# A change to a kernel

A Trainium2 kernel in raw Bass. Each change is traced through the code before it is run; then its result is given, and at the end why.

## The inputs

From the reference program:

~~~python
kernel_name = 'mk_seq_postln_d2_jaxref_r8_50f977'
~~~

The reference program's inputs, by name, type and shape:

~~~text
L0_attn_x: float32 [8, 512, 128]
L0_attn_Wq: float32 [128, 128]
L0_attn_Wm: float32 [128, 128]
L0_attn_W1: float32 [128, 256]
L0_attn_W2: float32 [256, 128]
L0_attn_g1: float32 [128]
L0_attn_b1: float32 [128]
L0_attn_g2: float32 [128]
L0_attn_b2: float32 [128]
L0_ffn_router_w: float32 [64, 128]
L0_ffn_w_gate: float32 [64, 128, 96]
L0_ffn_w_up: float32 [64, 128, 96]
L0_ffn_w_down: float32 [64, 96, 128]
L0_ffn_ws_gate_up: float32 [128, 192]
L0_ffn_ws_down: float32 [96, 128]
L1_attn_ln_w: float32 [128]
L1_attn_ln_b: float32 [128]
L1_attn_Wh: float32 [128, 512]
L1_attn_bh: float32 [512]
L1_attn_Wqk: float32 [128, 128]
L1_attn_bqk: float32 [128]
L1_attn_qk_w: float32 [4, 128]
L1_attn_qk_b: float32 [4, 128]
L1_attn_rel_table: float32 [32]
L1_attn_Wout: float32 [256, 128]
L1_attn_bout: float32 [128]
L1_ffn_Wg: float32 [8, 128]
L1_ffn_W1: float32 [8, 512, 128]
L1_ffn_b1: float32 [8, 512]
L1_ffn_Wo: float32 [128, 256]
L1_ffn_bo: float32 [128]
~~~

## The kernel

This version passes the check below. Parts that the changes do not touch are left out, as marked.

~~~python
import numpy as np
import concourse.bass as bass
from concourse import mybir
from contextlib import ExitStack
F32 = mybir.dt.float32
F32R = mybir.dt.float32r
I32 = mybir.dt.int32
U32 = mybir.dt.uint32
ALU = mybir.AluOpType
ACT = mybir.ActivationFunctionType
AX = mybir.AxisListType
P = 128
B, L, D = 8, 512, 128
T = B * L
NT = L // P
PAIRS = B // 2
EPS = 1e-5
H0, DH = 8, 16
ATTN_EPS = 1e-6
E0, K0N, F0, CAP = 64, 8, 96, 64
EP = E0 // 2
EP_EARLY = 12
ROW = D + E0
NKEY = T * K0N
NEG = -3.0e38
STRUCK = 3.0e38
G, HID, QK = 32, 256, 128
BIAS_SCALE = float(QK) ** 0.5
NBUCKET, MAXDIST = 32, 128
E1, H1 = 8, 256
MASKED = -1e30
NROWS = 5 + 4 + 4 + E1 + 4 * E1
AT = dict(zT=0, out=2, gate=2, y4=3, quads=3, gate2=3, v=4, outb=5, sim=6, off=7, av=8, w=9, x3=11, x3T=12, lg=13, y=6, z=11)
GATING = {13: (0, 1), 14: (2, 3, 4), 15: (5, 6, 7, 8)}
GATING_NEXT = {0: ((9, 10), (11,)), 1: ((12, 13), (14,))}
GATE_STEPS = 15
WEIGH = {2: 0, 3: 1, 5: 2, 7: 3, 9: 4, 11: 5, 13: 6, 15: 7}
def bcast_last(ap, n):
    shape = list(ap.shape) + [n]
    return ap.unsqueeze(len(shape) - 1).broadcast_to(shape)
def bcast_mid(ap, n):
    return ap.unsqueeze(1).broadcast_to([ap.shape[0], n, ap.shape[1]])
# ... lines 43 to 57 left out
def first(f):
    return isinstance(f, int) and f == 0
class StageC:
# ... lines 61 to 63 left out
        def k(name, shape, dt=F32):
            keep[name] = sb("c_" + name, shape, dt)
# ... lines 66 to 83 left out
        self.setup_cols = sem("c_setup_cols")
# ... lines 85 to 87 left out
        def k(name, shape, dt=F32):
            b[name] = sb("c_" + name, shape, dt)
# ... lines 90 to 113 left out
    def setup_sync(self, sp):
        k, i = self.k, self.inputs
        r = k["rows"]
        loads = [(r[0:1, :], i["ln_w"].unsqueeze(0)), (r[1:2, :], i["ln_b"].unsqueeze(0)),
                 (r[2:4, :], i["bh"][HID:2 * HID].rearrange("(h p) -> h p", p=P)), (r[4:5, :], i["bqk"].unsqueeze(0)),
                 (r[5:9, :], i["qk_w"]), (r[9:13, :], i["qk_b"]), (r[13:21, :], i["Wg"]),
                 (r[21:53, :], i["b1e"].rearrange("e (c p) -> (e c) p", p=P)),
                 (k["whqk"][:, 0:2 * HID], i["Wh"]), (k["whqk"][:, 2 * HID:], i["Wqk"]),
                 (k["bh_row"][:, :], i["bh"][0:HID].unsqueeze(0)), (k["rel"][:, 0:NBUCKET], i["rel_table"].unsqueeze(0)),
                 (k["wout"][:, :, :], i["Wout"].rearrange("(h p) d -> p h d", p=P)), (k["wo"][:, :], i["Wo"]),
                 (k["bo16"][:, :], i["bo"].partition_broadcast(16))]
        loads += [(k["bout"][:, j, :], i["bout"].unsqueeze(0)) for j in range(NT)]
        assert len(loads) == self.n_loads
        for dst, src in loads:
            sp.dma_start(dst, src).then_inc(self.setup_loaded, 16)
    def setup_sync_skew(self, sp):
        k, G2 = self.k, 2 * G - 1
        sp.wait_ge(self.setup_pool, self.pool_ext)
        for j in range(G):
            sp.dma_start(self.skew[j:j + 1, :], k["ext"][0:1, 0:G2]).then_inc(self.setup_skew, 16)
        sp.wait_ge(self.setup_skew, 16 * G)
        src = bass.AP(tensor=self.skew.tensor, offset=G - 1, ap=[[G2 - 1, G], [1, G]])
        for q in range(P // G):
            sp.dma_start(k["biasT"][q * G:(q + 1) * G, q * G:(q + 1) * G], src).then_inc(self.setup_skew, 16)
# ... lines 138 to 140 left out
        def chain(ins):
            c[0] += 1
            ins.then_inc(self.setup_pool, 1)
            pool.wait_ge(self.setup_pool, c[0])
# ... lines 145 to 172 left out
        self.pool_chain = chain
        self.pool_c = c
    def setup_pool_late(self, pool):
        g, k, chain = self.nc.gpsimd, self.k, self.pool_chain
        pool.wait_ge(self.act_setup, 2)
        cols = k["cols"]
        chain(g.tensor_scalar(k["whqk"][:, :], k["whqk"][:, :], cols[:, 0:1], None, ALU.mult))
        chain(g.tensor_copy(k["wh_hi"][:, :], k["whqk"][:, :]))
        chain(g.tensor_tensor(k["wh_lo"][:, :], k["whqk"][:, :], k["wh_hi"][:, :].bitcast(F32), ALU.subtract))
        chain(g.tensor_tensor(k["bcols"][:, :], k["bcols"][:, :], cols[:, 2:5], ALU.add))
        g.tensor_scalar(k["quadw"][:, :], cols[:, 5:7], 1.0 / G, None, ALU.mult)
        g.tensor_scalar(k["quadb"][:, :], cols[:, 9:11], 1.0 / G, None, ALU.mult)
        chain(g.tensor_copy(k["vb_hi"][:, :], k["vb"][:, :]))
        chain(g.tensor_tensor(k["vb_lo"][:, :], k["vb"][:, :], k["vb_hi"][:, :].bitcast(F32), ALU.subtract))
        chain(g.tensor_copy(k["wg_hi"][:, :], cols[:, 13:21]))
        chain(g.tensor_tensor(k["wg_lo"][:, :], cols[:, 13:21], k["wg_hi"][:, :].bitcast(F32), ALU.subtract))
        pool.wait_ge(self.setup_skew, 16 * (G + P // G))
        chain(g.affine_select(out=k["biasT"][:, :], in_=k["biasT"][:, :], compare_op=ALU.is_ge, fill=MASKED, base=0,
                              pattern=[[1, P]], channel_multiplier=-1))
        self.pool_done = self.pool_c[0]
    def setup_pe(self, pe):
        t, k, bank = self.nc.tensor, self.k, self.bank
        pe.wait_ge(self.setup_loaded, 16 * self.n_loads)
        pe.wait_ge(self.setup_pool, self.pool_consts)
        t.transpose(bank[3][:, 0:NROWS], k["rows"][:, :], self.ident[0:NROWS, 0:NROWS])
        for h in range(2):
            ins = t.transpose(bank[3][:, 128 + h * D:128 + (h + 1) * D], k["wo"][:, h * P:(h + 1) * P], self.ident[:, :])
        ins.then_inc(self.setup_cols, 1)
        pe.wait_ge(self.act_setup, 1)
        lnb = k["cols"][:, 1:2]
        t.matmul(bank[7][0:1, 0:HID], lnb, k["whqk"][:, 0:HID], start=True, stop=False)
        t.matmul(bank[7][0:1, 0:HID], k["one11"][:, :], k["bh_row"][:, :], start=False, stop=True)
        for c in range(3):
            ins = t.matmul(bank[3][:, c:c + 1], k["whqk"][:, HID + c * P:HID + (c + 1) * P], lnb, start=True, stop=True)
        ins.then_inc(self.setup_cols, 1)
    def setup_act(self, act):
        a, k, bank = self.nc.scalar, self.k, self.bank
        act.wait_ge(self.setup_cols, 1)
        a.copy(k["cols"][:, :], bank[3][:, 0:NROWS])
        a.copy(k["woT"][:, :, :], bank[3][:, 128:128 + 2 * D].rearrange("p (h d) -> p h d", h=2)).then_inc(self.act_setup, 1)
        act.wait_ge(self.setup_cols, 2)
        a.copy(k["vb"][:, :], bank[7][0:1, 0:HID])
        a.copy(k["bcols"][:, :], bank[3][:, 0:3]).then_inc(self.act_setup, 1)
    @staticmethod
    def bodies(eng, body):
        body(eng, 0, 1, r=0)
        body(eng, 1, 0, r=1, a=0)
        body(eng, 0, 1, r=2, a=1, f=0)
        with eng.Fori(0, (B - 4) // 2) as i:
            k = 2 * i
            body(eng, 1, 0, r=k + 3, a=k + 2, f=k + 1, t=k)
            body(eng, 0, 1, r=k + 4, a=k + 3, f=k + 2, t=k + 1)
        body(eng, 1, 0, r=B - 1, a=B - 2, f=B - 3, t=B - 4)
        body(eng, 0, 1, a=B - 1, f=B - 2, t=B - 3)
        body(eng, 1, 0, f=B - 1, t=B - 2)
        body(eng, 0, 1, t=B - 1)
    def sync(self, sp):
        b, s = self.b, self.s
        sp.wait_ge(self.rows_scattered, 16 * EP)
        self.load_contrib(sp, 0)
        for q in range(4):
            if q >= 2:
                sp.wait_ge(s["w1_mm"], 2 * (q - 1))
            dst = b[f"g{q % 2}"][:, :, :].rearrange("p h l -> p (h l)").rearrange("p (n d) -> p n d", d=D)
            sp.dma_start(dst, self.inputs["W1e"][2 * q:2 * q + 2].rearrange("e (c p) d -> p (e c) d", p=P)).then_inc(self.w1_loaded[q % 2], 16)
        def body(sp, ur, ua, r=None, a=None, f=None, t=None):
            if r is not None and not (isinstance(r, int) and r == B - 1):
                sp.wait_ge(s["sum_step"], 3 * r + 3)
                self.load_contrib(sp, r + 1)
            if t is not None:
                sp.wait_ge(s["outb"], t + 1)
                self.store_out(sp, t, ua)
        self.bodies(sp, body)
        for u in range(2):
            sp.wait_ge(self.out_stored[u], 16 * (B // 2) + 16)
    def load_contrib(self, sp, r):
        src = self.contrib_view[r] if isinstance(r, int) else self.contrib_view[bass.ds(r, 1)].rearrange("o p j d -> (o p) j d")
        sp.dma_start(self.b["c"][:, :, :], src).then_inc(self.contrib_loaded, 16)
    def store_out(self, sp, f, u):
        dst = self.out_view[f] if isinstance(f, int) else self.out_view[bass.ds(f, 1)].rearrange("o p j d -> (o p) j d")
        sp.dma_start(dst, self.b[f"outb{u}"][:, :].rearrange("p (j d) -> p j d", d=D)).then_inc(self.out_stored[u], 16)
    def pool(self, pool):
        g, b, s, k = self.nc.gpsimd, self.b, self.s, self.k
        def rstd(name, n, step, at, done):
            var = b["mv_" + name][:, :].rearrange("p (j t) -> p j t", t=2)[:, :, 1]
            pool.wait_ge(s["mv_" + name], n)
            g.tensor_tensor(b["rs_" + name][:, :], var, k["eps"][:, :], ALU.add).then_inc(s[step], 1)
            pool.wait_ge(s[step], at)
            g.tensor_tensor(b["rs_" + name][:, :], b["rs_" + name][:, :], k["mhalf"][:, :], ALU.pow).then_inc(s[done], 1)
        def add_expert(f, uf, e):
            pool.wait_ge(s["gc"], 8 * f + (e + 1))
            if e >= 2:
                pool.wait_ge(s["acc"], 7 * f + (e - 1))
            acc = b[f"acc{uf}"][:, :, :]
            g.tensor_tensor(acc, acc, b[f"g{e % 2}"][:, :, :], ALU.add).then_inc(s["acc"], 1)
# ... lines 268 to 318 left out
    def act(self, act):
        a_, b, s, k, bank = self.nc.scalar, self.b, self.s, self.k, self.bank
        cols, SIG = k["cols"], ACT.Sigmoid
        X, Y, Z = bank[5], bank[6], bank[7]
# ... lines 323 to 325 left out
        def gate(a, step, src, bias=None):
            if step >= 2:
                act.wait_ge(s["prod5"], 5 * a + (step - 1))
            kw = {} if bias is None else {"bias": bias}
            a_.activation(b[f"sgt{step % 2}"][:, :], src[:, :], SIG, **kw).then_inc(s["sig5"], 1)
        def sig(f, kk):
            e, h = divmod(kk, 2)
            act.wait_ge(s["b_mm"], 16 * f + (kk + 1))
            if kk >= 2 or not first(f):
                act.wait_ge(s["g"], 16 * f + (kk - 1))
            col = 21 + 4 * e + 2 + h
            a_.activation(b[f"sg{kk % 2}"][:, :], bank[2 * (kk % 2)][:, :], SIG, bias=cols[:, col:col + 1]).then_inc(s["sig"], 1)
# ... lines 338 to 389 left out
    def dve(self, dve):
        v, b, s, k, bank = self.nc.vector, self.b, self.s, self.k, self.bank
        cols = k["cols"]
        X, Y, Z = bank[5], bank[6], bank[7]
# ... lines 394 to 399 left out
        def stats(name, src, n):
            st = b["st_" + name][:, :].rearrange("p (j t) -> p j t", t=6)
            mv = b["mv_" + name][:, :].rearrange("p (j t) -> p j t", t=2)
            for j in range(NT):
                ins = v.bn_stats(st[:, j, :], src[:, j * D:(j + 1) * D])
            ins.then_inc(s["st_" + name], 1)
            dve.wait_ge(s["st_" + name], n)
            v.memset(self.landing(), 0.0)
            for j in range(NT):
                ins = v.bn_aggr(mv[:, j, :], st[:, j, :])
            ins.then_inc(s["mv_" + name], 1)
        def norm(name, dst, src, rs, done):
            mv = b["mv_" + name][:, :].rearrange("p (j t) -> p j t", t=2)
            for j in range(NT):
                ins = v.tensor_scalar(dst[:, j * D:(j + 1) * D], src[:, j * D:(j + 1) * D], mv[:, j, 0:1], rs[:, j:j + 1], ALU.subtract, ALU.mult)
            if done is not None:
                ins.then_inc(done, 1)
        def prod(a, step, src, dst, bias=None):
            dve.wait_ge(s["sig5"], 5 * a + (step + 1))
            sg = b[f"sgt{step % 2}"][:, :]
            if bias is None:
                v.tensor_tensor(dst, src[:, :], sg, ALU.mult).then_inc(s["prod5"], 1)
            else:
                v.scalar_tensor_tensor(out=dst, in0=src[:, :], scalar=bias, in1=sg, op0=ALU.add, op1=ALU.mult).then_inc(s["prod5"], 1)
        def half(f, kk):
            e, h = divmod(kk, 2)
            dve.wait_ge(s["sig"], 16 * f + (kk + 1))
            dve.wait_ge(s["a_mm"], 16 * f + (kk + 1))
            if h == 0 and e >= 3:
                dve.wait_ge(s["acc"], 7 * f + (e - 2))
            if h == 0 and e < 2 and not first(f):
                dve.wait_ge(s["acc"], 7 * f + (e - 1))
            col = 21 + 4 * e + h
            v.scalar_tensor_tensor(out=b[f"g{e % 2}"][:, h, :], in0=bank[2 * (kk % 2) + 1][:, :], scalar=cols[:, col:col + 1],
                                   in1=b[f"sg{kk % 2}"][:, :], op0=ALU.add, op1=ALU.mult).then_inc(s["g"], 1)
        def weigh(f, uf, e):
            dve.wait_ge(s["g"], 16 * f + (2 * e + 2))
            dve.wait_ge(s["cb_mm"], 8 * f + (e + 1))
            dst = b[f"acc{uf}"] if e == 0 else b[f"g{e % 2}"]
            v.tensor_tensor(dst[:, :, :], b[f"g{e % 2}"][:, :, :], bcast_mid(bank[4][:, :], 2), ALU.mult).then_inc(s["gc"], 1)
        def gating(a, step):
            def t3(n):
                return b[n][:, :].rearrange("p (j e) -> p j e", e=E1)
# ... lines 443 to 556 left out
    def pe(self, pe):
        t, b, s, k, bank = self.nc.tensor, self.b, self.s, self.k, self.bank
        X, Y, Z = bank[5], bank[6], bank[7]
        ident = self.ident
        def split3(dst, w_hi, w_lo, x_hi, x_lo, start=True, stop=True):
            t.matmul(dst, w_hi, x_hi, start=start, stop=False)
            t.matmul(dst, w_hi, x_lo, start=False, stop=False)
            return t.matmul(dst, w_lo, x_hi, start=False, stop=stop)
# ... lines 565 to 577 left out
        def up(f, uf, kk):
            e, h = divmod(kk, 2)
            xh, xl = b[f"x3h{uf}"][:, :], b[f"x3l{uf}"][:, :]
            for part, o, done in (("b", H1, "b_mm"), ("a", 0, "a_mm")):
                if kk >= 2 or not first(f):
                    pe.wait_ge(s["sig" if part == "b" else "g"], 16 * f + (kk - 1))
                w = slice(o + h * P, o + (h + 1) * P)
                split3(bank[2 * (kk % 2) + (part == "a")][:, :], b["w1_hi"][:, e, w], b["w1_lo"][:, e, w], xh, xl).then_inc(s[done], 1)
        def spread(f, uf, e):
            if e == 0:
                pe.wait_ge(s["combT"], f + 1)
            if e > 0 or not first(f):
                pe.wait_ge(s["gc"], 8 * f + e)
            t.matmul(bank[4][:, :], k["sel"][:, e, :], b[f"combT{uf}"][:, :], start=True, stop=True).then_inc(s["cb_mm"], 1)
# ... lines 592 to 690 left out
def build(nc, x_in, Wq, Wm, W1, W2, g1, b1, g2, b2, router_w, w_gate, w_up, w_down, ws_gate_up, ws_down,
          ln_w, ln_b, Wh, bh, Wqk, bqk, qk_w, qk_b, rel_table, Wout, bout, Wg, W1e, b1e, Wo, bo, out):
    ctx = ExitStack()
    with ctx:
        def scope():
            return ExitStack()
        def sb(name, shape, dt=F32, where=ctx):
            return where.enter_context(nc.sbuf_tensor(name, shape, dt))
        def sem(name):
            return ctx.enter_context(nc.semaphore(name))
        table = nc.dram_tensor("token_rows", (T + 1, ROW), F32, kind="Internal").ap()
        contrib = nc.dram_tensor("routed_rows", (NKEY, D), F32, kind="Internal").ap()
        ident = sb("ident", [P, P])
        base_all = sb("base_all", [P, B, NT * D])
        landing_all = sb("landing", [P, 96])
        cells = iter(range(96))
        def landing():
            c = next(cells)
            return landing_all[:, c:c + 1]
        C = StageC(nc, sb, sem, None)
        AB = scope()
        x1T_all = sb("x1T_all", [P, T], where=AB)
        y_all = x1T_all
        rows_all = sb("rows_all", [P, EP * ROW], where=AB)
        ZCOLS = 4096
        zeros = rows_all[:, 0:ZCOLS]
        keyT = sb("keyT", [P, T // 2], where=AB)
        cand = sb("cand", [P, CAP], where=AB)
        both = sb("both", [E0, 2 * CAP], where=AB)
# ... lines 720 to 725 left out
        wsgu_sb = sb("wsgu_sb", [P, 2 * F0], where=AB)
        wsd_sb = sb("wsd_sb", [F0, D], where=AB)
# ... lines 728 to 730 left out
        A = scope()
# ... lines 732 to 746 left out
        S = []
# ... lines 748 to 764 left out
        bank = [ctx.enter_context(nc.psum_tensor(f"bank{k}", [P, 512], F32)) for k in range(8)]
# ... lines 766 to 771 left out
        s_ = {n: sem(n) for n in names}
        x_loaded = [sem(f"x_loaded{u}") for u in range(2)]
        xw_stored = [sem(f"xw_stored{u}") for u in range(2)]
        gathered = [sem(f"gathered{m}") for m in range(8)]
        x_view = x_in.rearrange("b (j p) d -> b p j d", p=P)
        table_view = table[0:T, :].rearrange("(b j p) r -> b p j r", j=NT, p=P)
        zero_view = contrib.rearrange("(n p f) d -> n p (f d)", p=P, f=ZCOLS // D)
        NZ = NKEY * D // (P * ZCOLS)
        def tiles(ap, w=D):
            return ap.rearrange("p (j d) -> p j d", d=w)
        def carve(k, cols, parts=P):
            return rows_all[0:parts, k * 512:k * 512 + cols]
        x1s = [carve(5 * u, 512) for u in range(2)]
        sgs = [carve(1 + 5 * u, 512, F0) for u in range(2)]
        sus = [carve(2 + 5 * u, 512, F0) for u in range(2)]
        shs = [carve(3 + 5 * u, 512, F0) for u in range(2)]
        yss = [carve(4 + 5 * u, 512) for u in range(2)]
        def late_early(pair):
            if pair < EP_EARLY:
                return wgu_e[:, 2 * pair:2 * pair + 2], wd_e[:, 2 * pair:2 * pair + 2]
            k = 2 * (pair - EP_EARLY)
            return wgu_l[:, k:k + 2], wd_l[:, k:k + 2]
        def expert_silu(act, m):
            act.wait_ge(s_["gu_mm"], m + 1)
            if m >= 2:
                act.wait_ge(s_["hexp_sb"], m - 1)
            nc.scalar.activation(sil[m % 2][:, :], bank[2 + m % 2][0:F0, 0:P], ACT.Silu).then_inc(s_["sil_sb"], 1)
        def expert_weigh(dve, m):
            dve.wait_ge(s_["y_mm"], m + 1)
            for h in range(2):
                part = slice(h * CAP, (h + 1) * CAP)
                w = rows_all[part, m * ROW + D + 2 * m + h:m * ROW + D + 2 * m + h + 1]
                ins = nc.vector.tensor_scalar(y_all[part, m * D:(m + 1) * D], bank[4 + m % 2][part, 0:D], w, None, ALU.mult)
            ins.then_inc(s_["y_sb"], 1)
        def expert_up(pe, m):
            wgu, _ = late_early(m)
            pe.wait_ge(s_["xgT_sb"], m + 1)
            if m >= 2:
                pe.wait_ge(s_["hexp_sb"], m - 1)
            for gu in range(2):
                for h in range(2):
                    ins = nc.tensor.matmul(bank[2 + m % 2][0:F0, gu * P + h * CAP:gu * P + (h + 1) * CAP], wgu[:, h, gu, :],
                                           xgT[m % 2][:, h * CAP:(h + 1) * CAP], start=True, stop=True)
            ins.then_inc(s_["gu_mm"], 1)
        def expert_down(pe, m):
            _, wd = late_early(m)
            pe.wait_ge(s_["hexp_sb"], m + 1)
            if m >= 2:
                pe.wait_ge(s_["y_sb"], m - 1)
            for h in range(2):
                ins = nc.tensor.matmul(bank[4 + m % 2][h * CAP:(h + 1) * CAP, 0:D], hexp[m % 2][:, h * CAP:(h + 1) * CAP], wd[:, h, :],
                                       start=True, stop=True)
            ins.then_inc(s_["y_mm"], 1)
        C.bank, C.ident, C.landing, C.base_all = bank, ident, landing, base_all
        C.rows_scattered, C.y_sb = s_["rows_scattered"], s_["y_sb"]
        C.skew = nc.dram_tensor("bias_rows", (G, 2 * G - 1), F32, kind="Internal").ap()
        C.contrib_view = contrib.rearrange("(b j p k) d -> b p j (k d)", j=NT, p=P, k=K0N)
        C.out_view = out.rearrange("b (j p) d -> b p j d", p=P)
        C.inputs = dict(Wq=Wq, ln_w=ln_w, ln_b=ln_b, Wh=Wh, bh=bh, Wqk=Wqk, bqk=bqk, qk_w=qk_w, qk_b=qk_b, rel_table=rel_table,
                        Wout=Wout, bout=bout, Wg=Wg, W1e=W1e, b1e=b1e, Wo=Wo, bo=bo)
        block = ctx.enter_context(nc.Block())
        @block.gpsimd
        def _(pool):
            g = nc.gpsimd
            count = [0]
            def chain(ins):
                count[0] += 1
                ins.then_inc(s_["pool_setup"], 1)
                pool.wait_ge(s_["pool_setup"], count[0])
# ... lines 841 to 853 left out
            for u in range(2):
                g.memset(tiles(S[u]["q"][:, :], D + 4)[:, :, D:D + 4], 1.0).then_inc(s_["consts_ready"], 1)
                g.iota(keyc[u][:, :], pattern=[[-K0N * P, NT], [0, E0]], base=NKEY + 1 - K0N * L * PAIRS * u, channel_multiplier=-K0N,
                       allow_small_or_imprecise_dtypes=True).then_inc(s_["consts_ready"], 1)
            g.memset(epsc[:, :], EPS)
            g.memset(mhalf[:, :], -0.5).then_inc(s_["consts_ready"], 1)
            pool.wait_ge(s_["weights_ready"], 16 * 11)
            g.tensor_tensor(b12_bc[:, 0, :], b12_bc[:, 0, :], b12_bc[:, 1, :], ALU.add).then_inc(s_["consts_ready"], 1)
            pool.wait_ge(s_["consts_ready"], 8)
            C.setup_pool_early(pool)
            with pool.Fori(0, PAIRS) as i:
                for u in range(2):
                    s, n = S[u], 2 * i + (u + 1)
                    pool.wait_ge(x_loaded[u], 16 * i + 16)
                    g.tensor_tensor(s["r"][:, :], s["x"][:, :], s["x"][:, :], ALU.add).then_inc(s_["xr1"], 1)
                    pool.wait_ge(s_["xr1"], n)
                    g.tensor_tensor(tiles(s["r"][:, :]), tiles(s["r"][:, :]), bcast_mid(b12_bc[:, 0, :], NT), ALU.add).then_inc(s_["xr2"], 1)
                for u in range(2):
                    s, n = S[u], 2 * i + (u + 1)
                    pool.wait_ge(s_["mv1"], n)
                    var = tiles(s["mv"][:, :], 2)[:, :, 1]
                    g.tensor_tensor(s["rstd"][:, :], var, epsc[:, :], ALU.add).then_inc(s_["var_eps"], 1)
                    pool.wait_ge(s_["var_eps"], 4 * i + (u + 1))
                    g.tensor_tensor(s["rstd"][:, :], s["rstd"][:, :], mhalf[:, :], ALU.pow).then_inc(s_["rstd1"], 1)
                for u in range(2):
                    s, n = S[u], 2 * i + (u + 1)
                    pool.wait_ge(s_["mv3"], n)
                    var = tiles(s["mv3"][:, :], 2)[:, :, 1]
                    g.tensor_tensor(s["rstd3"][:, :], var, epsc[:, 0:NT], ALU.add).then_inc(s_["var_eps"], 1)
                    pool.wait_ge(s_["var_eps"], 4 * i + (u + 3))
                    g.tensor_tensor(s["rstd3"][:, :], s["rstd3"][:, :], mhalf[:, 0:NT], ALU.pow).then_inc(s_["rstd3"], 1)
                for u in range(2):
                    s, n = S[u], 2 * i + (u + 1)
                    pool.wait_ge(s_["x1T_sb"], n)
                    g.tensor_copy(x1T_all[:, bass.ds(i * L + u * (T // 2), L)], S[u]["x1T"]).then_inc(s_["x1T_kept"], 1)
                    pool.wait_ge(s_["incl_sb"], n)
                    g.tensor_tensor(s["incl"][:, :], keyc[u][:, :], s["incl"][:, :], ALU.subtract).then_inc(s_["ka_sb"], 1)
                    g.tensor_scalar(keyc[u][:, :], keyc[u][:, :], float(-K0N * L), None, ALU.add)
                    pool.wait_ge(s_["ka_sb"], n)
                    pool.wait_ge(s_["keyT_mm"], i + 1)
                    g.tensor_tensor(keys[:, :, u, :], tiles(s["incl"][:, :], E0), tiles(s["mask"][:, :], E0), ALU.mult).then_inc(s_["key_sb"], 1)
                    pool.wait_ge(s_["key_sb"], n)
            with pool.Fori(0, PAIRS) as i:
                for u in range(2):
                    n = 2 * i + (u + 1)
                    pool.wait_ge(s_["su_sb"], n)
                    g.tensor_tensor(shs[u], sgs[u], sus[u], ALU.mult).then_inc(s_["sh_sb"], 1)
                for u in range(2):
                    n = 2 * i + (u + 1)
                    pool.wait_ge(s_["ysh_sb"], n)
                    pool.wait_ge(x_loaded[u], 16 * i + 16 * (PAIRS + 1))
                    g.tensor_tensor(base_all[:, bass.ds(2 * i + u, 1), :].rearrange("p o d -> p (o d)"), x1s[u], yss[u], ALU.add).then_inc(s_["base_sb"], 1)
            C.setup_pool_late(pool)
            pool.wait_ge(s_["slot_index"], 2)
            pool.wait_ge(s_["x1T_kept"], B)
            pool.wait_ge(s_["base_sb"], B + 1)
            for u in range(2):
                pool.wait_ge(xw_stored[u], 16 * PAIRS + 16)
            pool.wait_ge(s_["zeros_written"], 16 * (NZ + 1))
            for m in range(EP):
                if m >= 8:
                    pool.wait_ge(gathered[m % 8], 16 * (m // 8))
                g.indirect_dma_start(rows_all[:, m * ROW:(m + 1) * ROW], None, table,
                                     bass.IndirectOffsetOnAxis(ap=tok_row[:, m:m + 1], axis=0)).then_inc(gathered[m % 8], 16)
            for m in range(EP):
                pool.wait_ge(s_["y_sb"], m + 1)
                g.indirect_dma_start(contrib, bass.IndirectOffsetOnAxis(ap=dest_row[:, m:m + 1], axis=0),
                                     y_all[:, m * D:(m + 1) * D], None, bounds_check=NKEY - 1, oob_is_err=False).then_inc(s_["rows_scattered"], 16)
            C.pool(pool)
        @block.sync
        def _(sp):
            for u in range(2):
                sp.dma_start(tiles(S[u]["x"][:, :]), x_view[PAIRS * u]).then_inc(x_loaded[u], 16)
            smalls = [(rw_sb[:, :], router_w), (Wq_sb[:, :], Wq), (Wm_sb[:, :], Wm), (W1_sb[:, :], W1),
                      (W2_sb[:, :, :], W2.rearrange("(h p) d -> p h d", p=P)),
                      (g1_bc[:, :], g1.partition_broadcast(P)), (g2_bc[:, :], g2.partition_broadcast(P)),
                      (b12_bc[:, 0, :], b1.partition_broadcast(P)), (b12_bc[:, 1, :], b2.partition_broadcast(P)),
                      (wsgu_sb[:, :], ws_gate_up), (wsd_sb[:, :], ws_down)]
            for dst, src in smalls:
                sp.dma_start(dst, src).then_inc(s_["weights_ready"], 16)
            C.setup_sync(sp)
            sp.wait_ge(s_["zero_tile"], 1)
            sp.dma_start(table[T:T + 1, :], zeros[0:1, 0:ROW]).then_inc(s_["zeros_written"], 16)
            with sp.Fori(0, PAIRS - 1) as i:
                for u in range(2):
                    sp.wait_ge(s_["xT_mm"], 2 * i + u + 1)
                    sp.wait_ge(s_["xr1"], 2 * i + u + 1)
                    sp.dma_start(tiles(S[u]["x"][:, :]), x_view[bass.ds(i + (PAIRS * u + 1), 1)].rearrange("o p j d -> (o p) j d")).then_inc(x_loaded[u], 16)
                for k in range(2):
                    sp.dma_start(zero_view[bass.ds(2 * i + k, 1)].rearrange("o p f -> (o p) f"), zeros).then_inc(s_["zeros_written"], 16)
                for u in range(2):
                    sp.wait_ge(s_["x1_sb"], 2 * i + u + 1)
                    sp.wait_ge(s_["w_sb"], 2 * i + u + 1)
                    sp.dma_start(table_view[bass.ds(i + PAIRS * u, 1)].rearrange("o p j d -> (o p) j d"), tiles(S[u]["xw"][:, :], ROW)).then_inc(xw_stored[u], 16)
            for u in range(2):
                sp.wait_ge(s_["x1_sb"], 2 * (PAIRS - 1) + u + 1)
                sp.wait_ge(s_["w_sb"], 2 * (PAIRS - 1) + u + 1)
                sp.dma_start(table_view[PAIRS - 1 + PAIRS * u], tiles(S[u]["xw"][:, :], ROW)).then_inc(xw_stored[u], 16)
            for k in range(2 * (PAIRS - 1), NZ):
                sp.dma_start(zero_view[k], zeros).then_inc(s_["zeros_written"], 16)
            C.setup_sync_skew(sp)
            for u in range(2):
                sp.wait_ge(xw_stored[u], 16 * PAIRS + 16)
            sp.wait_ge(s_["zeros_written"], 16 * (NZ + 1))
            with sp.Fori(0, PAIRS) as i:
                for u in range(2):
                    sp.wait_ge(s_["base_sb"], 2 * i + 1)
                    sp.dma_start(tiles(x1s[u]), table_view[bass.ds(2 * i + u, 1), :, :, 0:D].rearrange("o p j d -> (o p) j d")).then_inc(x_loaded[u], 16)
            C.sync(sp)
        @block.scalar
        def _(act):
            a = nc.scalar
            act.wait_ge(s_["weights_ready"], 16 * 11)
            n = 2 * EP_EARLY
# ... lines 968 to 971 left out
            act.wait_ge(s_["rwT_mm"], 1)
            a.copy(rwT[:, :], bank[2][:, 0:E0]).then_inc(s_["rwT_sb"], 1)
            act.wait_ge(s_["consts_ready"], 8)
            with act.Fori(0, PAIRS) as i:
                for u in range(2):
                    n = 2 * i + (u + 1)
                    act.wait_ge(s_["xT_mm"], n)
                    a.copy(S[u]["xT"][:, :], bank[4 * u][:, :]).then_inc(s_["xT_sb"], 1)
                for u in range(2):
                    s, n = S[u], 2 * i + (u + 1)
# ... lines 982 to 986 left out
                for u in range(2):
                    s, n = S[u], 2 * i + (u + 1)
                    act.wait_ge(s_["featT_mm"], n)
                    a.copy(s["featT"][:, :], bank[4 * u][:, :]).then_inc(s_["featT_sb"], 1)
                for u in range(2):
                    s, n = S[u], 2 * i + (u + 1)
                    act.wait_ge(s_["msgT_mm"], n)
                    a.copy(s["msgT"][:, :], bank[4 * u][:, :]).then_inc(s_["msgT_sb"], 1)
                for u in range(2):
                    s, n = S[u], 2 * i + (u + 1)
                    act.wait_ge(s_["m2T_mm"], n)
                    a.copy(s["m2T"][:, :], bank[4 * u + 2][:, :]).then_inc(s_["m2T_sb"], 1)
                for u in range(2):
                    s, n = S[u], 2 * i + (u + 1)
# ... lines 1001 to 1003 left out
                for u in range(2):
                    n = 2 * i + (u + 1)
                    act.wait_ge(s_["x1T_mm"], n)
                    a.copy(S[u]["x1T"], bank[4 * u][:, :]).then_inc(s_["x1T_sb"], 1)
                for u in range(2):
                    s, n = S[u], 2 * i + (u + 1)
                    act.wait_ge(s_["lg_mm"], n)
                    a.copy(s["lg"][:, :], bank[4 * u + 1][:, 0:NT * E0]).then_inc(s_["lg_sb"], 1)
                for u in range(2):
                    s, n = S[u], 2 * i + (u + 1)
                    act.wait_ge(s_["d_sb"], n)
                    a.activation(s["ex"][:, :], s["ex"][:, :], ACT.Exp).then_inc(s_["ex_sb"], 1)
                act.wait_ge(s_["keyT_mm"], i + 2)
                a.copy(keyT[:, bass.ds(i * L, L)], bank[3][:, :]).then_inc(s_["keyT_sb"], 1)
            for u in range(2):
                act.wait_ge(xw_stored[u], 16 * PAIRS + 16)
            act.wait_ge(s_["key_sb"], B)
            KL = EP - EP_EARLY
            for k in range(0, 2 * KL, KL // 2):
                e0 = 2 * EP_EARLY + k
                n = KL // 2
                act.dma_start(wgu_l[:, k:k + n, 0, :], w_gate[e0:e0 + n].rearrange("e p f -> p e f")).then_inc(s_["late_weights"], 16)
                act.dma_start(wgu_l[:, k:k + n, 1, :], w_up[e0:e0 + n].rearrange("e p f -> p e f")).then_inc(s_["late_weights"], 16)
                act.dma_start(wd_l[:, k:k + n, :], w_down[e0:e0 + n].rearrange("e p f -> p e f")).then_inc(s_["late_weights"], 16)
            act.wait_ge(s_["zeros_written"], 16 * (NZ + 1))
            with act.Fori(0, PAIRS) as i:
                for u in range(2):
                    n = 2 * i + (u + 1)
                    act.wait_ge(s_["sg_mm"], n)
                    a.activation(sgs[u], bank[4 * u][0:F0, :], ACT.Silu)
                    a.copy(sus[u], bank[4 * u + 1][0:F0, :]).then_inc(s_["su_sb"], 1)
                for u in range(2):
                    n = 2 * i + (u + 1)
                    act.wait_ge(s_["ysh_mm"], n)
                    a.copy(yss[u], bank[4 * u + 2][:, :]).then_inc(s_["ysh_sb"], 1)
            C.setup_act(act)
            for m in range(EP):
                act.wait_ge(s_["xgT_mm"], m + 1)
                a.copy(xgT[m % 2][:, :], bank[m % 2][:, 0:P]).then_inc(s_["xgT_sb"], 1)
                if m >= 1:
                    expert_silu(act, m - 1)
            expert_silu(act, EP - 1)
            C.act(act)
        @block.vector
        def _(dve):
            v = nc.vector
            v.memset(landing(), 0.0).then_inc(s_["keyT_mm"], 1)
            v.memset(landing(), 0.0).then_inc(s_["keyT_sb"], 1)
            v.memset(landing(), 0.0).then_inc(s_["base_sb"], 1)
            for u in range(2):
                v.memset(landing(), 0.0).then_inc(xw_stored[u], 16)
            dve.wait_ge(s_["consts_ready"], 8)
            with dve.Fori(0, PAIRS) as i:
                for u in range(2):
                    s, n = S[u], 2 * i + (u + 1)
                    dve.wait_ge(s_["eq"], n)
                    v.scalar_tensor_tensor(out=s["feat"][:, :], in0=bank[4 * u + 1][:, :], scalar=0.0, in1=s["e"][:, :],
                                           op0=ALU.max, op1=ALU.add).then_inc(s_["feat_sb"], 1)
                for u in range(2):
                    s, n = S[u], 2 * i + (u + 1)
# ... lines 1064 to 1066 left out
                for u in range(2):
                    s, n = S[u], 2 * i + (u + 1)
                    dve.wait_ge(s_["num_mm"], n)
                    v.tensor_scalar(s["z"][:, :], bank[4 * u + 2][:, 256:256 + NT * H0], ATTN_EPS, None, ALU.add).then_inc(s_["z_step"], 1)
                    dve.wait_ge(s_["z_step"], 2 * n - 1)
                    v.reciprocal(s["z"][:, :], s["z"][:, :]).then_inc(s_["z_step"], 1)
# ... lines 1073 to 1118 left out
                        ins = v.bn_aggr(mv[:, j, :], st[:, j, :])
                    ins.then_inc(s_["mv3"], 1)
                for u in range(2):
                    s, n = S[u], 2 * i + (u + 1)
                    mv, xw = tiles(s["mv3"][:, :], 2), tiles(s["xw"][:, :], ROW)
                    dve.wait_ge(s_["rstd3"], n)
                    dve.wait_ge(xw_stored[u], 16 * i + 16)
                    for j in range(NT):
                        ins = v.tensor_scalar(xw[:, j, 0:D], s["r"][:, j * D:(j + 1) * D], mv[:, j, 0:1], s["rstd3"][:, j:j + 1], ALU.subtract, ALU.mult)
                    ins.then_inc(s_["x1_sb"], 1)
                for u in range(2):
                    s, n = S[u], 2 * i + (u + 1)
                    dve.wait_ge(s_["lg_sb"], n)
# ... lines 1132 to 1136 left out
                    dve.wait_ge(s_["pick_step"], 3 * n - 2)
                    v.tensor_tensor(tiles(s["ex"][:, :], E0), lg, bcast_last(top[:, :, 0], E0), ALU.subtract).then_inc(s_["d_sb"], 1)
                    for j in range(NT):
                        ins = v.match_replace(tiles(s["zap"][:, :], E0)[:, j, :], top[:, j, :], lg[:, j, :], NEG)
# ... lines 1141 to 1143 left out
                    dve.wait_ge(s_["pick_step"], 3 * n)
                    v.tensor_tensor_scan(s["incl"][:, :], reset[:, :], s["mask"][:, :], 0.0, ALU.mult, ALU.add).then_inc(s_["incl_sb"], 1)
                for u in range(2):
                    s, n = S[u], 2 * i + (u + 1)
                    xw = tiles(s["xw"][:, :], ROW)
                    dve.wait_ge(s_["ex_sb"], n)
                    v.tensor_tensor(s["ex"][:, :], s["ex"][:, :], s["mask"][:, :], ALU.mult).then_inc(s_["soft_step"], 1)
                    dve.wait_ge(s_["soft_step"], 3 * n - 2)
                    v.tensor_reduce(s["esum"][:, :], tiles(s["ex"][:, :], E0), AX.X, ALU.add).then_inc(s_["soft_step"], 1)
                    dve.wait_ge(s_["soft_step"], 3 * n - 1)
                    v.reciprocal(s["esum"][:, :], s["esum"][:, :]).then_inc(s_["soft_step"], 1)
                    dve.wait_ge(s_["soft_step"], 3 * n)
                    v.tensor_tensor(xw[:, :, D:ROW], tiles(s["ex"][:, :], E0), bcast_last(s["esum"][:, :], E0), ALU.mult).then_inc(s_["w_sb"], 1)
            rounds = [0]
            def step(ins):
                rounds[0] += 1
                ins.then_inc(s_["round_done"], 1)
                dve.wait_ge(s_["round_done"], rounds[0])
            dve.wait_ge(s_["keyT_sb"], PAIRS + 1)
            for r in range(CAP // 8):
                step(v.max(cand[:, 8 * r:8 * r + 8], keyT[:, :]))
# ... lines 1165 to 1189 left out
        def _(pe):
            t = nc.tensor
            def transposes(dst, src, w=D):
                for j in range(NT):
                    ins = t.transpose(dst[:, j * P:(j + 1) * P], src[:, j * w:j * w + P], ident[:, :])
                return ins
# ... lines 1196 to 1199 left out
            with pe.Fori(0, PAIRS) as i:
# ... lines 1201 to 1230 left out
                for u in range(2):
# ... lines 1232 to 1234 left out
                    for j in range(NT):
                        t.matmul(bank[4 * u + 1][:, j * D:(j + 1) * D], s["msgT"][:, j * P:(j + 1) * P], Wm_sb[:, :], start=True, stop=True)
                pe.wait_ge(s_["keyT_sb"], i + 1)
                for u in range(2):
                    s, n = S[u], 2 * i + (u + 1)
# ... lines 1240 to 1250 left out
                for u in range(2):
                    s, n = S[u], 2 * i + (u + 1)
                    pe.wait_ge(s_["x1_sb"], n)
                    transposes(bank[4 * u], s["xw"], ROW).then_inc(s_["x1T_mm"], 1)
                for u in range(2):
                    n = 2 * i + (u + 1)
                    pe.wait_ge(s_["x1T_sb"], n)
                    for j in range(NT):
                        ins = t.matmul(bank[4 * u + 1][:, j * E0:(j + 1) * E0], S[u]["x1T"][:, j * P:(j + 1) * P], rwT[:, :], start=True, stop=True)
                    ins.then_inc(s_["lg_mm"], 1)
                pe.wait_ge(s_["key_sb"], 2 * i + 2)
                for j in range(NT):
                    ins = t.transpose(bank[3][:, j * P:(j + 1) * P], keys[:, j, :, :].rearrange("p u e -> p (u e)"), ident[:, :])
                ins.then_inc(s_["keyT_mm"], 1)
            with pe.Fori(0, PAIRS) as i:
                for u in range(2):
                    n = 2 * i + (u + 1)
                    xs = x1T_all[:, bass.ds(i * 2 * L + u * L, L)]
                    t.matmul(bank[4 * u][0:F0, :], wsgu_sb[:, 0:F0], xs, start=True, stop=True)
                    t.matmul(bank[4 * u + 1][0:F0, :], wsgu_sb[:, F0:2 * F0], xs, start=True, stop=True).then_inc(s_["sg_mm"], 1)
                for u in range(2):
                    n = 2 * i + (u + 1)
                    pe.wait_ge(s_["sh_sb"], n)
                    for j in range(NT):
                        ins = t.matmul(bank[4 * u + 2][:, j * D:(j + 1) * D], shs[u][:, j * P:(j + 1) * P], wsd_sb[:, :], start=True, stop=True)
                    ins.then_inc(s_["ysh_mm"], 1)
            C.setup_pe(pe)
            pe.wait_ge(s_["slots_sb"], 1)
            pe.wait_ge(s_["ysh_sb"], B)
            t.transpose(bank[6][0:CAP, 0:E0], slot_key[:, :], ident[0:E0, 0:E0]).then_inc(s_["slotT_mm"], 1)
            pe.wait_ge(s_["early_weights"], 16 * 3)
            for m in range(EP + 2):
                if m == EP_EARLY:
                    pe.wait_ge(s_["late_weights"], 16 * 12)
                if m < EP:
                    pe.wait_ge(gathered[m % 8], 16 * (m // 8 + 1))
                    t.transpose(bank[m % 2][:, 0:P], rows_all[:, m * ROW:m * ROW + D], ident[:, :]).then_inc(s_["xgT_mm"], 1)
                if 1 <= m <= EP:
                    expert_up(pe, m - 1)
# ... lines 1290 to 1292 left out
_INS = ["L0_attn_x", "L0_attn_Wq", "L0_attn_Wm", "L0_attn_W1", "L0_attn_W2", "L0_attn_g1", "L0_attn_b1", "L0_attn_g2",
# ... lines 1294 to 1297 left out
def kernel(**inputs):
# ... lines 1299 to 1302 left out
    for name in _INS:
        a = np.ascontiguousarray(inputs[name])
        arrays[f"in_{name}"] = a
        args.append(nc.dram_tensor(f"in_{name}", a.shape, mybir.dt.from_np(a.dtype), kind="ExternalInput").ap())
    out = nc.dram_tensor("out_0", (B, L, D), F32, kind="ExternalOutput").ap()
# ... lines 1308 to 1311 left out
~~~

## The check

Each version is built for the chip and then run in the instruction-level simulator with its race detector on. The run must end, and the outputs must be finite and agree with the reference within bounds. A version can fail by a data race, a semaphore race, a deadlock, NaN or inf, wrong values, a read of memory that it has not written, or a refusal by the build. The simulator fills memory that was never written with NaN and refuses most reads of bytes that still belong to an earlier tile. The race detector takes semaphore waits and drains, with what follows from them, as order. Queue order serves between TensorE's matmuls and transposes, except in the row-tile case below; on another engine it does not order a compute instruction's write after an earlier compute instruction's read, whatever the distance. It also counts as data races, when nothing orders them, two engines on one PSUM bank and 32-partition quadrant, reads included; two matmuls from different row tiles of one tiling mode into one bank and quadrant; and two Pool instructions in which different Q7 cores both read or both write the same 16 partitions, the cores being counted from each operand's start partition. A wait on an engine's compute instruction covers its earlier compute instructions. Most reads of SBUF or PSUM bytes last written under another tensor's name are refused, padding included.

## Change 1, to the kernel above

~~~diff
--- before.py
+++ after.py
@@ -186,6 +186,8 @@
         chain(g.tensor_tensor(k["vb_lo"][:, :], k["vb"][:, :], k["vb_hi"][:, :].bitcast(F32), ALU.subtract))
         chain(g.tensor_copy(k["wg_hi"][:, :], cols[:, 13:21]))
         chain(g.tensor_tensor(k["wg_lo"][:, :], cols[:, 13:21], k["wg_hi"][:, :].bitcast(F32), ALU.subtract))
+    def setup_pool_bias(self, pool):
+        g, k, chain = self.nc.gpsimd, self.k, self.pool_chain
         pool.wait_ge(self.setup_skew, 16 * (G + P // G))
         chain(g.affine_select(out=k["biasT"][:, :], in_=k["biasT"][:, :], compare_op=ALU.is_ge, fill=MASKED, base=0,
                               pattern=[[1, P]], channel_multiplier=-1))
@@ -779,13 +781,13 @@
         NZ = NKEY * D // (P * ZCOLS)
         def tiles(ap, w=D):
             return ap.rearrange("p (j d) -> p j d", d=w)
+        base_rows = base_all[:, :, :].rearrange("p b (j d) -> p b j d", d=D)
         def carve(k, cols, parts=P):
             return rows_all[0:parts, k * 512:k * 512 + cols]
-        x1s = [carve(5 * u, 512) for u in range(2)]
-        sgs = [carve(1 + 5 * u, 512, F0) for u in range(2)]
-        sus = [carve(2 + 5 * u, 512, F0) for u in range(2)]
-        shs = [carve(3 + 5 * u, 512, F0) for u in range(2)]
-        yss = [carve(4 + 5 * u, 512) for u in range(2)]
+        sgs = [carve(0 + 4 * u, 512, F0) for u in range(2)]
+        sus = [carve(1 + 4 * u, 512, F0) for u in range(2)]
+        shs = [carve(2 + 4 * u, 512, F0) for u in range(2)]
+        yss = [carve(3 + 4 * u, 512) for u in range(2)]
         def late_early(pair):
             if pair < EP_EARLY:
                 return wgu_e[:, 2 * pair:2 * pair + 2], wd_e[:, 2 * pair:2 * pair + 2]
@@ -893,28 +895,35 @@
                     pool.wait_ge(s_["keyT_mm"], i + 1)
                     g.tensor_tensor(keys[:, :, u, :], tiles(s["incl"][:, :], E0), tiles(s["mask"][:, :], E0), ALU.mult).then_inc(s_["key_sb"], 1)
                     pool.wait_ge(s_["key_sb"], n)
-            with pool.Fori(0, PAIRS) as i:
-                for u in range(2):
-                    n = 2 * i + (u + 1)
-                    pool.wait_ge(s_["su_sb"], n)
-                    g.tensor_tensor(shs[u], sgs[u], sus[u], ALU.mult).then_inc(s_["sh_sb"], 1)
-                for u in range(2):
-                    n = 2 * i + (u + 1)
-                    pool.wait_ge(s_["ysh_sb"], n)
-                    pool.wait_ge(x_loaded[u], 16 * i + 16 * (PAIRS + 1))
-                    g.tensor_tensor(base_all[:, bass.ds(2 * i + u, 1), :].rearrange("p o d -> p (o d)"), x1s[u], yss[u], ALU.add).then_inc(s_["base_sb"], 1)
             C.setup_pool_late(pool)
+            def shared_product(n, u):
+                pool.wait_ge(s_["su_sb"], n)
+                g.tensor_tensor(shs[u], sgs[u], sus[u], ALU.mult).then_inc(s_["sh_sb"], 1)
+            def base_sum(b, n, u):
+                pool.wait_ge(s_["ysh_sb"], n)
+                dst = base_all[:, b, :] if isinstance(b, int) else base_all[:, bass.ds(b, 1), :].rearrange("p o d -> p (o d)")
+                g.tensor_tensor(dst, dst, yss[u], ALU.add).then_inc(s_["base_sb"], 1)
+            for u in range(2):
+                pool.wait_ge(xw_stored[u], 32 * PAIRS + 16)
+            shared_product(1, 0)
+            with pool.Fori(0, PAIRS - 1) as i:
+                shared_product(2 * i + 2, 1)
+                base_sum(2 * i, 2 * i + 1, 0)
+                shared_product(2 * i + 3, 0)
+                base_sum(2 * i + 1, 2 * i + 2, 1)
+            shared_product(B, 1)
+            base_sum(B - 2, B - 1, 0)
+            base_sum(B - 1, B, 1)
             pool.wait_ge(s_["slot_index"], 2)
             pool.wait_ge(s_["x1T_kept"], B)
-            pool.wait_ge(s_["base_sb"], B + 1)
-            for u in range(2):
-                pool.wait_ge(xw_stored[u], 16 * PAIRS + 16)
+            pool.wait_ge(s_["base_sb"], B)
             pool.wait_ge(s_["zeros_written"], 16 * (NZ + 1))
             for m in range(EP):
                 if m >= 8:
                     pool.wait_ge(gathered[m % 8], 16 * (m // 8))
                 g.indirect_dma_start(rows_all[:, m * ROW:(m + 1) * ROW], None, table,
                                      bass.IndirectOffsetOnAxis(ap=tok_row[:, m:m + 1], axis=0)).then_inc(gathered[m % 8], 16)
+            C.setup_pool_bias(pool)
             for m in range(EP):
                 pool.wait_ge(s_["y_sb"], m + 1)
                 g.indirect_dma_start(contrib, bass.IndirectOffsetOnAxis(ap=dest_row[:, m:m + 1], axis=0),
@@ -934,6 +943,8 @@
             C.setup_sync(sp)
             sp.wait_ge(s_["zero_tile"], 1)
             sp.dma_start(table[T:T + 1, :], zeros[0:1, 0:ROW]).then_inc(s_["zeros_written"], 16)
+            for k in range(2 * (PAIRS - 1), NZ):
+                sp.dma_start(zero_view[k], zeros).then_inc(s_["zeros_written"], 16)
             with sp.Fori(0, PAIRS - 1) as i:
                 for u in range(2):
                     sp.wait_ge(s_["xT_mm"], 2 * i + u + 1)
@@ -944,21 +955,16 @@
                 for u in range(2):
                     sp.wait_ge(s_["x1_sb"], 2 * i + u + 1)
                     sp.wait_ge(s_["w_sb"], 2 * i + u + 1)
-                    sp.dma_start(table_view[bass.ds(i + PAIRS * u, 1)].rearrange("o p j d -> (o p) j d"), tiles(S[u]["xw"][:, :], ROW)).then_inc(xw_stored[u], 16)
+                    xw = tiles(S[u]["xw"][:, :], ROW)
+                    sp.dma_start(table_view[bass.ds(i + PAIRS * u, 1)].rearrange("o p j d -> (o p) j d"), xw).then_inc(xw_stored[u], 16)
+                    sp.dma_start(base_rows[:, bass.ds(i + PAIRS * u, 1)].rearrange("p o j d -> p (o j) d"), xw[:, :, 0:D]).then_inc(xw_stored[u], 16)
             for u in range(2):
                 sp.wait_ge(s_["x1_sb"], 2 * (PAIRS - 1) + u + 1)
                 sp.wait_ge(s_["w_sb"], 2 * (PAIRS - 1) + u + 1)
-                sp.dma_start(table_view[PAIRS - 1 + PAIRS * u], tiles(S[u]["xw"][:, :], ROW)).then_inc(xw_stored[u], 16)
-            for k in range(2 * (PAIRS - 1), NZ):
-                sp.dma_start(zero_view[k], zeros).then_inc(s_["zeros_written"], 16)
+                xw = tiles(S[u]["xw"][:, :], ROW)
+                sp.dma_start(table_view[PAIRS - 1 + PAIRS * u], xw).then_inc(xw_stored[u], 16)
+                sp.dma_start(base_rows[:, PAIRS - 1 + PAIRS * u], xw[:, :, 0:D]).then_inc(xw_stored[u], 16)
             C.setup_sync_skew(sp)
-            for u in range(2):
-                sp.wait_ge(xw_stored[u], 16 * PAIRS + 16)
-            sp.wait_ge(s_["zeros_written"], 16 * (NZ + 1))
-            with sp.Fori(0, PAIRS) as i:
-                for u in range(2):
-                    sp.wait_ge(s_["base_sb"], 2 * i + 1)
-                    sp.dma_start(tiles(x1s[u]), table_view[bass.ds(2 * i + u, 1), :, :, 0:D].rearrange("o p j d -> (o p) j d")).then_inc(x_loaded[u], 16)
             C.sync(sp)
         @block.scalar
         def _(act):
@@ -1016,7 +1022,7 @@
                 act.wait_ge(s_["keyT_mm"], i + 2)
                 a.copy(keyT[:, bass.ds(i * L, L)], bank[3][:, :]).then_inc(s_["keyT_sb"], 1)
             for u in range(2):
-                act.wait_ge(xw_stored[u], 16 * PAIRS + 16)
+                act.wait_ge(xw_stored[u], 32 * PAIRS + 16)
             act.wait_ge(s_["key_sb"], B)
             KL = EP - EP_EARLY
             for k in range(0, 2 * KL, KL // 2):
@@ -1025,18 +1031,24 @@
                 act.dma_start(wgu_l[:, k:k + n, 0, :], w_gate[e0:e0 + n].rearrange("e p f -> p e f")).then_inc(s_["late_weights"], 16)
                 act.dma_start(wgu_l[:, k:k + n, 1, :], w_up[e0:e0 + n].rearrange("e p f -> p e f")).then_inc(s_["late_weights"], 16)
                 act.dma_start(wd_l[:, k:k + n, :], w_down[e0:e0 + n].rearrange("e p f -> p e f")).then_inc(s_["late_weights"], 16)
+            C.setup_act(act)
             act.wait_ge(s_["zeros_written"], 16 * (NZ + 1))
-            with act.Fori(0, PAIRS) as i:
-                for u in range(2):
-                    n = 2 * i + (u + 1)
-                    act.wait_ge(s_["sg_mm"], n)
-                    a.activation(sgs[u], bank[4 * u][0:F0, :], ACT.Silu)
-                    a.copy(sus[u], bank[4 * u + 1][0:F0, :]).then_inc(s_["su_sb"], 1)
-                for u in range(2):
-                    n = 2 * i + (u + 1)
-                    act.wait_ge(s_["ysh_mm"], n)
-                    a.copy(yss[u], bank[4 * u + 2][:, :]).then_inc(s_["ysh_sb"], 1)
-            C.setup_act(act)
+            def shared_up(n, u):
+                act.wait_ge(s_["sg_mm"], n)
+                a.activation(sgs[u], bank[4 * u][0:F0, :], ACT.Silu)
+                a.copy(sus[u], bank[4 * u + 1][0:F0, :]).then_inc(s_["su_sb"], 1)
+            def shared_down(n, u):
+                act.wait_ge(s_["ysh_mm"], n)
+                a.copy(yss[u], bank[4 * u + 2][:, :]).then_inc(s_["ysh_sb"], 1)
+            shared_up(1, 0)
+            with act.Fori(0, PAIRS - 1) as i:
+                shared_up(2 * i + 2, 1)
+                shared_down(2 * i + 1, 0)
+                shared_up(2 * i + 3, 0)
+                shared_down(2 * i + 2, 1)
+            shared_up(B, 1)
+            shared_down(B - 1, 0)
+            shared_down(B, 1)
             for m in range(EP):
                 act.wait_ge(s_["xgT_mm"], m + 1)
                 a.copy(xgT[m % 2][:, :], bank[m % 2][:, 0:P]).then_inc(s_["xgT_sb"], 1)
@@ -1049,7 +1061,6 @@
             v = nc.vector
             v.memset(landing(), 0.0).then_inc(s_["keyT_mm"], 1)
             v.memset(landing(), 0.0).then_inc(s_["keyT_sb"], 1)
-            v.memset(landing(), 0.0).then_inc(s_["base_sb"], 1)
             for u in range(2):
                 v.memset(landing(), 0.0).then_inc(xw_stored[u], 16)
             dve.wait_ge(s_["consts_ready"], 8)
@@ -1122,7 +1133,7 @@
                     s, n = S[u], 2 * i + (u + 1)
                     mv, xw = tiles(s["mv3"][:, :], 2), tiles(s["xw"][:, :], ROW)
                     dve.wait_ge(s_["rstd3"], n)
-                    dve.wait_ge(xw_stored[u], 16 * i + 16)
+                    dve.wait_ge(xw_stored[u], 32 * i + 16)
                     for j in range(NT):
                         ins = v.tensor_scalar(xw[:, j, 0:D], s["r"][:, j * D:(j + 1) * D], mv[:, j, 0:1], s["rstd3"][:, j:j + 1], ALU.subtract, ALU.mult)
                     ins.then_inc(s_["x1_sb"], 1)
@@ -1262,19 +1273,26 @@
                 for j in range(NT):
                     ins = t.transpose(bank[3][:, j * P:(j + 1) * P], keys[:, j, :, :].rearrange("p u e -> p (u e)"), ident[:, :])
                 ins.then_inc(s_["keyT_mm"], 1)
-            with pe.Fori(0, PAIRS) as i:
-                for u in range(2):
-                    n = 2 * i + (u + 1)
-                    xs = x1T_all[:, bass.ds(i * 2 * L + u * L, L)]
-                    t.matmul(bank[4 * u][0:F0, :], wsgu_sb[:, 0:F0], xs, start=True, stop=True)
-                    t.matmul(bank[4 * u + 1][0:F0, :], wsgu_sb[:, F0:2 * F0], xs, start=True, stop=True).then_inc(s_["sg_mm"], 1)
-                for u in range(2):
-                    n = 2 * i + (u + 1)
-                    pe.wait_ge(s_["sh_sb"], n)
-                    for j in range(NT):
-                        ins = t.matmul(bank[4 * u + 2][:, j * D:(j + 1) * D], shs[u][:, j * P:(j + 1) * P], wsd_sb[:, :], start=True, stop=True)
-                    ins.then_inc(s_["ysh_mm"], 1)
             C.setup_pe(pe)
+            def shared_up(b, u):
+                xs = x1T_all[:, b * L:(b + 1) * L] if isinstance(b, int) else x1T_all[:, bass.ds(b * L, L)]
+                t.matmul(bank[4 * u][0:F0, :], wsgu_sb[:, 0:F0], xs, start=True, stop=True)
+                t.matmul(bank[4 * u + 1][0:F0, :], wsgu_sb[:, F0:2 * F0], xs, start=True, stop=True).then_inc(s_["sg_mm"], 1)
+            def shared_down(n, u):
+                pe.wait_ge(s_["sh_sb"], n)
+                for j in range(NT):
+                    ins = t.matmul(bank[4 * u + 2][:, j * D:(j + 1) * D], shs[u][:, j * P:(j + 1) * P], wsd_sb[:, :], start=True, stop=True)
+                ins.then_inc(s_["ysh_mm"], 1)
+            pe.wait_ge(s_["x1T_kept"], B)
+            shared_up(0, 0)
+            with pe.Fori(0, PAIRS - 1) as i:
+                shared_up(2 * i + 1, 1)
+                shared_down(2 * i + 1, 0)
+                shared_up(2 * i + 2, 0)
+                shared_down(2 * i + 2, 1)
+            shared_up(B - 1, 1)
+            shared_down(B - 1, 0)
+            shared_down(B, 1)
             pe.wait_ge(s_["slots_sb"], 1)
             pe.wait_ge(s_["ysh_sb"], B)
             t.transpose(bank[6][0:CAP, 0:E0], slot_key[:, :], ident[0:E0, 0:E0]).then_inc(s_["slotT_mm"], 1)
~~~

### Trace

1. The hunks, in order.
 - `setup_pool_late` is split. The `setup_skew` wait, the `affine_select` on `biasT` and the code after it become `setup_pool_bias`.
 - `x1s` goes; `sgs`, `sus`, `shs`, `yss` move to `rows_all` columns 0 to 4095; `base_rows` views `base_all`.
 - Pool: `C.setup_pool_late` now precedes the shared expert loop, which becomes a skewed pipeline. `base_sum` adds in place on `base_all`, and `setup_pool_bias` follows the gathers.
 - SP: two `zero_view` stores move ahead. Each `xw` store gets a second DMA into `base_all`, and the `x1s` reload loop is removed.
 - ACT: the wait becomes `32 * PAIRS + 16`, `C.setup_act` moves ahead of the shared loop, and the loop is skewed.
 - DVE: the `base_sb` seed goes; the wait becomes `32 * i + 16`.
 - PE: `C.setup_pe` moves directly behind the main loop, ahead of the shared matmuls (banks 0, 1, 2, 4, 5, 6), which are skewed.

2. `xw_stored[u]` counts. DVE seeds 16 and each trip adds two DMAs, 32. At trip 0 DVE waits for 16, at trip 2 for 80, at trip 3 for 112 = 16 + 3·32. SP issues the stores of trip i only after `x1_sb` of trip i, so no later DMA can fill the count. The total is 16 + 4·32 = 144, which is `32 * PAIRS + 16` on Pool and ACT. Each wait needs the full sum of everything issued, so neither of the two DMAs sharing the semaphore can be missed.

3. `zeros_written` counts. NZ = 32768·128 / (128·4096) = 8. There is one store for the table row, `range(6, 8)` gives two, and three trips of two give six: 9 in all, against `16 * (NZ + 1)` = 144. The moved stores still follow `sp.wait_ge(s_["zero_tile"], 1)`. ACT waits for 144 before its first write to `sgs[0]` over `zeros`, and Pool's `shs` write comes behind `su_sb`. This closes.

4. The carve. Indices are 0 to 3 for u=0 and 4 to 7 for u=1, so the highest column is 4095 and none overlap. The gathers into `rows_all` follow `base_sb` ≥ 8, which covers all Pool reads of those buffers; `base_sb` = 8 also follows the last `ysh_sb`, hence the last PE and ACT uses.

5. `base_all` content. Trip i, u stores batch i + 4u from `xw[:, :, 0:D]` into `base_rows[:, i + 4u]`. `x1T_all` holds the same batch at column `i * L + u * 2048`. `base_sum(b, b + 1, b % 2)` pairs batch b with `shared_up(b, b % 2)`. The DMA pattern keeps partitions in dim 0 and merges o (size 1) with j, so it is legal. Pool waits for `xw_stored` 144 on both u before reading. Whether another buffer views `base_all` during the main loop lies in lines left out.

6. The skewed pipeline, with counts.
 - Pool issues product 1, then per trip product 2i+2, sum of batch 2i, product 2i+3, sum of batch 2i+1. After trip 2 come product 8, sum 6, sum 7: 8 products and 8 sums.
 - Does PE overwrite banks 0 and 1 too early? `shared_up(2 * i + 2, 0)` follows `shared_down(2 * i + 1, 0)`, which waits for `sh_sb` ≥ 2i+1; Pool's product 2i+1 waited for `su_sb` 2i+1, after ACT's reads. For u=1, `shared_up(2 * i + 1, 1)` has `sh_sb` ≥ 2i behind it.
 - Bank 2: `shared_down(2i+3, 0)` waits for `sh_sb` 2i+3, and that product follows Pool's wait for `ysh_sb` 2i+1. Bank 6 is alike with 2i+2.
 - `shs[0]`: product 2i+3 comes after `ysh_sb` 2i+1, so the PE reads are done. `yss[0]`: ACT's write n=2i+3 waits for `ysh_mm`, which needs `sh_sb` 2i+3, issued behind the sum that read it. `sgs[0]`: `sg_mm` 2i+3 comes after `sh_sb` 2i+1. All hold, and no cycle appears.

7. Deadlock through the moved setup. SP issues `setup_loaded` early. PE's `setup_pe` needs `act_setup` 1, ACT's `setup_act` needs `setup_cols` 1, and Pool needs `act_setup` 2. ACT reaches `setup_act` after `xw_stored` 144 and `key_sb` 8, neither of which depends on the late setup. `setup_pool_bias` waits for `setup_skew`, which SP issues after `pool_ext`. Nothing printed here waits in a circle.

8. The moved `C.setup_pe(pe)` and its banks. Its first write is `t.transpose(bank[3][:, 0:NROWS], k["rows"][:, :], ...)`, with NROWS = 5+4+4+8+32 = 53, so columns 0 to 52 of bank 3; then columns 128 to 383. Who last used bank 3? The PE main loop ends each trip with four transposes into `bank[3]` and `ins.then_inc(s_["keyT_mm"], 1)`. ACT then does `act.wait_ge(s_["keyT_mm"], i + 2)` and `a.copy(keyT[:, bass.ds(i * L, L)], bank[3][:, :]).then_inc(s_["keyT_sb"], 1)`.

9. Is that last read ordered before `setup_pe`? `keyT_sb` starts at 1 from the DVE seed. PE waits `pe.wait_ge(s_["keyT_sb"], i + 1)`: 1 at trip 0, 2 at trip 1, 4 at trip 3. Four means the seed plus the copies of trips 0, 1 and 2. The copy of trip 3 raises it to 5, and no PE wait asks for 5.

10. Could another wait cover it? Between the last `keyT_mm` and the transpose PE meets only `pe.wait_ge(self.setup_loaded, 16 * self.n_loads)` and `pe.wait_ge(self.setup_pool, self.pool_consts)`. The first counts DMAs that SP issued before the main loop. `pool_consts` is not set in the printed `setup_pool_late`; the part before it, partly left out, runs in `C.setup_pool_early(pool)` ahead of Pool's main loop. Even a late Pool value would not help from `setup_pool_late`: its first chained instruction follows `act_setup` 2, which itself needs `setup_pe`. `key_sb` ≥ 8 in the last trip precedes the last `keyT_mm`, so it says nothing of the copy that follows. The new `x1T_kept` wait stands after `C.setup_pe(pe)`, and concerns the x1T copies.

11. What did the old order give? The old PE shared loop waited for `sh_sb`; Pool's product waited for `su_sb`, and ACT's `su_sb` came behind its last `keyT` copy in program order, with the wait covering earlier instructions. Moving `setup_pe` ahead of that loop removes the chain. The later wait `act_setup` 1 comes after the transposes into bank 3, too late.

12. Effect. After the fourth keyT group PE can issue the 53-column transpose at once, while ACT is only released by `keyT_mm` = 5 and reads all 512 columns of bank 3. The write and the read are unordered on the same bytes, and two engines share one bank and quadrant. The Trainium skill states that such an overlap raises a collision with wrong reads and that the chip does not arbitrate. The race detector counts it on any schedule, since no semaphore path exists.

13. Remaining places. Banks 0, 1, 4, 5 at `shared_up`: the x1T and logits copies precede `key_sb` through `lg_sb` and the pick chain. Bank 7's earlier users are in left-out lines.

14. Weighing. The counts, the skewed pipeline and the `base_all` DMAs hold. The one fault is the unordered PE write of bank 3 in `setup_pe` against ACT's last `keyT` copy. It should be met at the end of the main loop, before any output, as a data race; wrong keys would only be a consequence. The forecast is a data race on PSUM bank 3.

Verdict before the run: it fails with a data race (chance of passing: 4 in 100).

### Result

The version failed with a data race.

~~~text
PsumBankConflict: PSUM bank conflict (core 0): Activation READ(bank3) and the earlier PE WRITE(bank3) both use PSUM bank 3, partitions 0-31, and nothing orders them: the earlier instruction is PE instruction #428 and engine Activation is only synchronized with PE instructions through #425.
Prior Instruction I-4291 :  PE Matmult out=[dt.float32@bank3_set+256:[[512, 128], [1, 128]]] in=[dt.float32@ident_set:[[128, 128], [1, 128]], dt.float32@c_wo_set+128:[[256, 128], [1, 128]]] start_tensor_calc=True stop_tensor_calc=True is_transpose=True tile_size=(128, 128) tile_position=(0, 0)  update:S[c_setup_cols]++1
Current Instruction I-1297 : ACT TensorCopy out=[dt.float32@keyT_set:R[Activation_tmp_1302][[2048, 128], [1, 512]]] in=[dt.float32@bank3_set:[[512, 128], [1, 512]]]  update:S[keyT_sb]++1
~~~

## Trying a fix

Steps 8 to 12 found it: I-4291, PE #428, is `setup_pe`'s last `c_wo` transpose into bank 3 at column 256, and I-1297 is ACT's last `keyT` copy, ordered only through #425. PE must wait for `keyT_sb` at `PAIRS + 1` before `C.setup_pe(pe)`.

~~~diff
--- before.py
+++ after.py
@@ -1274,4 +1274,5 @@
                     ins = t.transpose(bank[3][:, j * P:(j + 1) * P], keys[:, j, :, :].rearrange("p u e -> p (u e)"), ident[:, :])
                 ins.then_inc(s_["keyT_mm"], 1)
+            pe.wait_ge(s_["keyT_sb"], PAIRS + 1)
             C.setup_pe(pe)
             def shared_up(b, u):
~~~

The DVE seed and four ACT copies bring `keyT_sb` to 5, so the wait orders every copy from bank 3 before the first setup transpose. ACT needs only the fourth `keyT_mm` increment, already issued, so no circle arises. The early setup stays. What remains open is a fault beyond the stop: left-out users of bank 7, waits that still count the removed `base_sb` seed, or aliases of the carved buffers. A pass is likely. Chance of passing: 83 in 100.

The patched version passed the check.

The run confirms that `PAIRS + 1` orders the fourth `keyT` copy before `setup_pe`; the patched version was not run on a chip. The patch cures the fault and keeps the early setup. It gives up only the overlap of that copy with the setup transposes, which was the race itself. "PE must wait" before the call is too narrow: the same wait inside `setup_pe`, ahead of its first transpose, would order it too.

## Why change 1 failed

The deciding rule is that a PE write and an ACT read of one PSUM bank and quadrant must be ordered, even on disjoint columns. It comes from the check and from the Trainium skill's PSUM page, by which such overlaps are not arbitrated and mostly give the reader wrong data. Before the change, the `su_sb` and `sh_sb` waits of the shared loop protected these lines. A chip is exposed too (not run).

The trace in hindsight. The forecast of the trace was right. Step 9 decided it by the count, step 10 excluded the other waits, and step 11 found the lost chain; all three hold. Step 12 named the first setup transpose as the overlapping write; the message reports a later one of the same group, which leaves the cause unchanged. Step 10 rests partly on `pool_consts`, whose value is left out, and the message confirms that no order came from it. On the doubts about earlier users of `base_all` and bank 7, the check found nothing in the patched version.

To carry over. When a block that writes a PSUM bank is moved up to the end of a loop, compare the writer's last wait on the reader's semaphore with the final count including the seed, and list the waits in the code that used to stand between them.
